# A change to a kernel

A Trainium2 kernel in raw Bass. Each change is traced through the code before it is run; then its result is given, and at the end why.

## The inputs

From the reference program:

~~~python
kernel_name = 'mk_gnn_resnorm_d1_gnn_r8_e7dcf2'
_drawn_inputs = setup_inputs
def setup_inputs(seed: int=0):
    np.random.seed(seed)
    _w = jnp.asarray
    def _rec_inputs():
        import jax
        import jax.numpy as jnp
        _gk = jax.random.key(seed)
        x = -0.0008691 + 1 * jax.random.normal(jax.random.fold_in(_gk, 1), (12500, 128), jnp.float32)
        src = jax.random.randint(jax.random.fold_in(_gk, 2), (400000,), 0, 12500, jnp.int32)
        dst = jax.random.randint(jax.random.fold_in(_gk, 3), (400000,), 0, 12500, jnp.int32)
        _o = jnp.argsort(dst, stable=True)
        src = src[_o]
        dst = dst[_o]
        edge_type_2 = jax.random.randint(jax.random.fold_in(_gk, 12), (400000,), 0, 2, jnp.int32)
        return (x, src, dst, edge_type_2)
    x, src, dst, edge_type_2 = _rec_inputs()
    def _L0_gnn_setup():
        import jax, jax.numpy as jnp
        import numpy as np
        IN_DIM = 128
        OUT_DIM = 128
        N_NODES = 1250
        N_EDGES = 80000
        key = jax.random.key(seed)
        ks = jax.random.split(key, 9)
        X = jax.random.normal(ks[0], (N_NODES, IN_DIM), dtype=jnp.float32)
        edge_index = jax.random.randint(ks[1], (2, N_EDGES), 0, N_NODES, dtype=jnp.int64)
        edge_types = jax.random.randint(ks[2], (N_EDGES,), 0, 2, dtype=jnp.int64)
        s = 1.0 / np.sqrt(IN_DIM)
        W_data = jax.random.uniform(ks[3], (OUT_DIM, IN_DIM), minval=-s, maxval=s, dtype=jnp.float32)
        b_data = jax.random.uniform(ks[4], (OUT_DIM,), minval=-s, maxval=s, dtype=jnp.float32)
        W_control = jax.random.uniform(ks[5], (OUT_DIM, IN_DIM), minval=-s, maxval=s, dtype=jnp.float32)
        b_control = jax.random.uniform(ks[6], (OUT_DIM,), minval=-s, maxval=s, dtype=jnp.float32)
        W_self = jax.random.uniform(ks[7], (OUT_DIM, IN_DIM), minval=-s, maxval=s, dtype=jnp.float32)
        b_self = jax.random.uniform(ks[8], (OUT_DIM,), minval=-s, maxval=s, dtype=jnp.float32)
        return {'X': X, 'edge_index': edge_index, 'edge_types': edge_types, 'W_data': W_data, 'b_data': b_data, 'W_control': W_control, 'b_control': b_control, 'W_self': W_self, 'b_self': b_self}
    _L0_gnn_all = _L0_gnn_setup()
    _L0_gnn_in = {k: v for k, v in _L0_gnn_all.items() if k in ('W_data', 'b_data', 'W_control', 'b_control', 'W_self', 'b_self')}
    del _L0_gnn_all
    return {'x': x, 'src': src, 'dst': dst, 'edge_type_2': edge_type_2, 'L0_gnn_W_data': _L0_gnn_in['W_data'], 'L0_gnn_b_data': _L0_gnn_in['b_data'], 'L0_gnn_W_control': _L0_gnn_in['W_control'], 'L0_gnn_b_control': _L0_gnn_in['b_control'], 'L0_gnn_W_self': _L0_gnn_in['W_self'], 'L0_gnn_b_self': _L0_gnn_in['b_self']}
def setup_inputs(seed=0):
    import zlib
    import numpy as np
    out = dict(_drawn_inputs(seed))
    spreads = {}
    factors = {'L0_gnn_b_self': 3.344}
    for name, (base, spread) in spreads.items():
        noise = np.random.default_rng([zlib.crc32(name.encode()), seed]).standard_normal(out[name].shape)
        drawn = base * np.exp(spread * noise) if base else spread * noise
        out[name] = jnp.asarray(drawn.astype(out[name].dtype))
    for name, factor in factors.items():
        out[name] = (out[name] * factor).astype(out[name].dtype)
    return out
~~~

## The kernel

This version passes the check below. Parts that the changes do not touch are left out, as marked.

~~~python
from collections import namedtuple
from contextlib import ExitStack
import numpy as np
import concourse.bass as bass
from concourse import mybir
F32 = mybir.dt.float32
F32R = mybir.dt.float32r
BF16 = mybir.dt.bfloat16
F16 = mybir.dt.float16
I32 = mybir.dt.int32
ALU = mybir.AluOpType
ACT = mybir.ActivationFunctionType
AX = mybir.AxisListType
P = 128
D = 128
GT = 5
WIN = 32
EPS = 1e-5
WIDE = 512
GROUP = 160
COLS = 2 * GROUP
NODES = 20
# ... lines 23 to 26 left out
TURNS = GROUP // NODES
DGROUPS = 40
DENSE = GROUP * DGROUPS
PASSES = 2 * DGROUPS
BATCHES = PASSES * TURNS
GATHER_0 = 1585
EPOCH = 8
EPOCH_NODES = 4 * 2 * GT * EPOCH
MARGIN = 64
SPAN = EPOCH_NODES + 2 * MARGIN + WIN
WIN_0 = 4 * GATHER_0 - MARGIN
KEY_TILES = 1620
EW = 64
PAIR = 2 * EW
# ... lines 41 to 47 stand in the diff
def gnn_resnorm(nc, x, src, dst, etype, w_data, b_data, w_ctrl, b_ctrl, w_self, b_self, out):
    N, _ = x.shape
    E, = src.shape
    TILES = E // P
    GROUPS = (TILES - GATHER_0) // GT
    PAIRS = GROUPS // 2
    EPOCHS = -(-PAIRS // EPOCH)
    KGROUPS = -(-DENSE // KNODES)
    XBLOCKS = -(-N // P)
    SIDE = XBLOCKS // 2 // TURNS * TURNS
    HALVES = (XBLOCKS - SIDE, SIDE)
    XCH = XBLOCKS // XB
# ... lines 60 to 65 stand in the diff
    slots = [0] + [TURNS * p + o for p in range(PASSES) for o in (3, 7)][:-1]
    gather_step = [slots[i * (len(slots) - 1) // (PAIRS - 1)] for i in range(PAIRS)]
    taken = set()
    def place(s):
        while s in taken:
            s += 1
        taken.add(s)
        return s
    sum_step = [place(s + 1) for s in gather_step]
    assert all(b == a + 1 for a, b in zip(gather_step, sum_step))
    def batch_of(g):
        nb = KBATCHES * g
        return 2 * TURNS * (nb // TURNS) + nb % TURNS
    def last_batch_of(g):
        nb = KBATCHES * g + KBATCHES - 1
        return 2 * TURNS * (nb // TURNS) + TURNS + nb % TURNS
    ptr_step, key_step = {}, {}
    for g in range(1, KGROUPS):
        ptr_step[g] = place(6 if g == 1 else max(batch_of(g) - 22, key_step[g - 1] + 4))
        key_step[g] = place(batch_of(g) - 5)
        assert key_step[g] < batch_of(g) - 2
        assert g < 2 or ptr_step[g] >= key_step[g - 1] + 4 and key_step[g] >= last_batch_of(g - 2) - 1
    def fin_step(G):
        return TURNS * (2 * G + 2) + TURNS - 1
# ... lines 90 to 94 left out
    for e in range(EPOCHS):
        base = WIN_0 + EPOCH_NODES * e
        n0 = max(base, DENSE)
        n1 = N if e == EPOCHS - 1 else base + EPOCH_NODES
        k = -(-(n1 - n0) // P)
        cut = [n0 + (n1 - n0) * i // k for i in range(k + 1)]
        end = sum_step[min(EPOCH * (e + 1), PAIRS) - 1]
# ... lines 102 to 107 left out
    assert TAIL == 4 and ends[0].dense and ends[1].dense and not any(v.dense for v in ends[2:])
    units = []
    for s, v in sorted((w for w in wanted if w not in tail_wanted), key=lambda w: w[0]):
        turn = place(max([s] + [u.turn + 1 for u in units[-1:]] + [u.out + 1 for u in units[-2:-1]]))
        first = max(turn + 1, units[-1].out + 1 if units else 0)
        gaps = [t for t in range(first, first + TURNS // 2) if t % TURNS == TURNS - 1 and t not in taken]
        units.append(v._replace(turn=turn, out=place(gaps[0] if gaps else first)))
    assert all(b.turn > a.out for a, b in zip(units, units[2:]))
    UNITS = len(units)
    last_of = {(v.n0 - WIN_0) // EPOCH_NODES: i for i, v in enumerate(units) if not v.dense}
    epoch_of = {i: e for e, i in last_of.items()}
    assert sorted(last_of) == list(range(EPOCHS - 1))
    turn_at = {v.turn: i for i, v in enumerate(units)}
    out_at = {v.out: i for i, v in enumerate(units)}
    assert len(turn_at) == UNITS and len(out_at) == UNITS
    for v in units:
        if not v.dense:
            e = (v.n0 - WIN_0) // EPOCH_NODES
            assert e + 2 >= EPOCHS or v.out + 2 < sum_step[EPOCH * (e + 2) - 1]
        else:
            assert v.out < fin_step(v.n0 // GROUP + 2), v
            assert v.out < key_step.get(v.n0 // KNODES + DEG_RING, BATCHES + TURNS)
    TURN_END = BATCHES + 3
    STEPS = max(max(taken) + 4, BATCHES + TURNS)
    assert max(v.out for v in units) < BATCHES + TURNS
    gather_at = {s: r for r, s in enumerate(gather_step)}
    sums_at = {s: r for r, s in enumerate(sum_step)}.get
    keys_at = {s: g for g, s in key_step.items()}.get
# ... lines 136 to 142 stand in the diff
        return s if 0 <= s < BATCHES else None
    def apply_at(s):
        return s - TURNS if TURNS <= s < BATCHES + TURNS else None
    def on_act(n, z):
        lasts = n // TURNS + (n % TURNS == TURNS - 1 and z == 1)
# ... lines 148 to 158 stand in the diff
        k, more = SIDE // TURNS, HALVES[0] - SIDE
        return list(range(k * r, k * r + k)) + [SIDE + i for i in range(more) if r == TURNS - more + i]
    job, jobs = {}, 2
    for s in range(STEPS):
        here = [k for k, f in (("keys", keys_at), ("ptr", ptr_at), ("sums", sums_at),
                               ("turn", turn_at.get), ("out", out_at.get))
                if f(s) is not None]
        assert len(here) <= 1, (s, here)
        if here:
            job[s] = jobs
            jobs += 1
# ... lines 170 to 172 left out
    def ptr_job(g):
        return 0 if g == 0 else job[ptr_step[g]]
    ctx = ExitStack()
    with ctx:
# ... lines 177 to 181 left out
        def sem(name):
            return ctx.enter_context(nc.semaphore(name))
# ... lines 184 to 190 left out
        x2_raw = under("x2_raw", [P, XBLOCKS, 2 * D])
        x2 = sb("x2", [P, XBLOCKS, 2 * D], F32R)
# ... lines 193 to 204 left out
        w_t = sb("w_t", [P, 3, D])
        bias3 = sb("bias3", [P, D])
# ... lines 207 to 226 left out
        std = sb("std", [P, 2])
        rstd = sb("rstd", [P, 2])
        shift = sb("shift", [P, 2])
        eps_t = sb("eps_t", [P, 1])
# ... lines 231 to 251 left out
        turned = cnt[:, 0:SIDE * COLS].rearrange("p (j c) -> p j c", j=TURNS)
        def counts(q, half):
            if half:
                return turned[:, :, 2 * NODES * q:2 * NODES * q + 2 * NODES]
            return cnt[:, COLS * q:COLS * q + COLS].rearrange("p (j c) -> p j c", j=TURNS)
# ... lines 257 to 264 left out
        iota_q, iota_p = iotas[:, 0:2 * XBLOCKS], iotas[:, 2 * XBLOCKS:2 * XBLOCKS + P]
# ... lines 266 to 283 left out
        assert O + GROUPS + 3 * D <= CELL
        K = KCOLS
# ... lines 286 to 290 left out
        b9_f = acc_1f[0:9, 7 * K:7 * K + D]
        b9_h = acc_1f[0:9, 7 * K + D:7 * K + D + D // 2].bitcast(BF16)
        assert 7 * K + D + D // 2 <= 2 * SPAN and 3 * K <= 3 * D
        acc_all = cnt_raw[:, 0:XBLOCKS * P]
# ... lines 295 to 307 left out
        apply_ps = psum("apply_ps")
        sum_ps = psum("sum_ps")
        misc = psum("misc")
        end_ps = [build_ps[1][:, 0:D], build_ps[1][:, WIDE:WIDE + D], build_ps[0][:, WIDE:WIDE + D],
                  apply_ps[:, 0:D]]
        HOT = slice(0, WIN)
        TABLES = slice(WIN, WIN + P + 2 * XBLOCKS)
        IOTA_N = slice(WIN + P + 2 * XBLOCKS, WIN + P + 2 * XBLOCKS + P // 2)
        hot_table = const_ps[:, HOT].bitcast(BF16)
        tables = const_ps[:, TABLES].bitcast(BF16).rearrange("p (w r) -> p w r", r=2)
        table_p = tables[:, 0:P, :]
        table_q = (tables[:, P:P + 2 * HALVES[0], :], tables[:, P + 2 * HALVES[0]:P + 2 * XBLOCKS, :])
        iota_n = const_ps[:, IOTA_N].bitcast(BF16)
        staged_c = start_hot[:, :, :].rearrange("p k n -> p (k n)")[:, 0:IOTA_N.stop]
        twice = staged_c[:, TABLES].bitcast(BF16).rearrange("p (w r) -> p w r", r=2)
        lists_loaded = [sem(f"lists_loaded{i}") for i in range(len(LISTS))]
# ... lines 324 to 329 stand in the diff
        win_loaded = [sem(f"win_loaded{i}") for i in range(2)]
        xu_loaded = [sem(f"xu_loaded{i}") for i in range(3)]
        iota_done = sem("iota_done")
        ident_zero = sem("ident_zero")
        ident_ready = sem("ident_ready")
        dve_step = sem("dve_step")
        act_step = sem("act_step")
        lists_ready = sem("lists_ready")
        lists_turned = sem("lists_turned")
        lists_stored = sem("lists_stored")
        weights_turned = sem("weights_turned")
        wt_ready = sem("wt_ready")
        dkeys_ready = sem("dkeys_ready")
        dkeys_written = sem("dkeys_written")
        tail_ready = sem("tail_ready")
# ... lines 345 to 352 left out
        rows_ready = sem("rows_ready")
# ... lines 354 to 399 left out
        src_k, dst_k, typ_k = (a[0:KEY_TILES * P].rearrange("(c p e) -> c p e", c=DKCH, p=P)
                               for a in (src, dst, etype))
        src_v, dst_v, typ_v = (a.rearrange("(t e) -> t e", e=P) for a in (src, dst, etype))
        key_flat = key_dram.rearrange("r w -> (r w)").rearrange("(c p e) -> c p e", c=DKCH, p=P)
        key0_flat = key0_dram.rearrange("r w -> (r w)").rearrange("(p e) -> p e", p=P)
        key1_flat = key1_dram.rearrange("r w -> (r w)").rearrange("(c p e) -> c p e", c=2, p=P)
        LATE_UNITS = -(-N // P)
        WINDOWS = -(-N // LW)
        assert WINDOWS * LW == XBLOCKS * P
# ... lines 409 to 414 left out
        KEY_STORES = key_stores(DKCH - 1)
        def late_rows(u):
            return min(P, N - u * P)
        @block.sync
        def _(sp):
            def load_lists(b):
                for k, view in enumerate((src_g, dst_g, typ_g)):
                    sp.dma_start(list_i[b][k][0:LISTS[b], :], view[b * P:b * P + LISTS[b], :]
# ... lines 423 to 430 left out
            def store_unit(i, n0, r):
                sp.wait_ge(out_ready, i + 1)
                sp.dma_start(out[n0:n0 + r, :], y_sb[0:r, i % 2, :]).then_inc(out_written[i % 2], 16)
            def load_dkeys(c):
                for k, view in enumerate((src_k, dst_k, typ_k)):
                    sp.dma_start(dk_in[c % 2][k], view[c, :, :]).then_inc(dkeys_loaded[c % 2], 16)
            def store_dkeys(c):
                sp.wait_ge(dkeys_ready, c + 1)
                if c == 0:
                    sp.dma_start(key0_flat, dk_f).then_inc(dkeys_written, 16)
# ... lines 441 to 446 stand in the diff
            for b in range(1, len(LISTS)):
                load_lists(b)
            for k, w in enumerate((w_self, w_data, w_ctrl)):
                sp.dma_start(w_nat[:, k, :], w).then_inc(weights_loaded, 16)
            sp.dma_start(base_i, dst_g[:, 0:1].rearrange("g o -> o g"), allow_slow_non_contiguous=True
# ... lines 452 to 471 stand in the diff
            for s in range(STEPS):
                g = ptr_at(s + 2)
                if g is not None and g + 1 < KGROUPS:
                    sp.wait_ge(win_taken, g + 1)
                    load_window(g + 1)
                if s - 3 in out_at:
                    i = out_at[s - 3]
                    if i + 3 < UNITS:
                        sp.wait_ge(y_ready, i + 1)
                        load_unit(i + 3, units[i + 3].n0, units[i + 3].r)
                    store_unit(i, units[i].n0, units[i].r)
                if s == TURN_END - 24:
                    sp.wait_ge(ptr_ready, KGROUPS)
                    sp.wait_ge(keys_ready, KGROUPS)
                    for j, v in enumerate(ends):
# ... lines 487 to 498 left out
            with sp.If(general > 0):
                for k, b in enumerate((b_data, b_ctrl)):
                    sp.dma_start((late_data, late_bias)[k], b.partition_broadcast(P)
                                 ).then_inc(late_bias_loaded, 16)
                with sp.Fori(0, TILES) as t:
                    sp.wait_ge(late_tile_done, t + 1)
                    for k, view in enumerate((src_v, dst_v, typ_v)):
# ... lines 506 to 519 left out
        def _(pool):
# ... lines 521 to 529 left out
            pool.iota(iota_q[:, 0:2 * HALVES[0]], pattern=[[XBLOCKS, 2], [1, HALVES[0]]], base=1,
                      channel_multiplier=0).then_inc(iota_done, 1)
            pool.iota(iota_q[:, 2 * HALVES[0]:2 * XBLOCKS], pattern=[[XBLOCKS, 2], [1, SIDE]], base=1 + HALVES[0],
                      channel_multiplier=0).then_inc(iota_done, 1)
            pool.iota(iota_p, pattern=[[1, P]], base=0, channel_multiplier=0).then_inc(iota_done, 1)
            pool.iota(iota_i, pattern=[[2, P]], base=0, channel_multiplier=0).then_inc(iota_done, 1)
            def gather_keys(g):
                pool.wait_ge(ptr_ready, g + 1)
                if g in (0, 1, 3):
                    pool.wait_ge(dkeys_written, key_stores(0 if g == 0 else 1 if g == 1 else DKCH - 1))
                pool.indirect_dma_start(
                    out=key_raw[:, :], out_offset=None, in_=keys_in(g),
                    in_offset=bass.IndirectOffsetOnAxis(ap=key_at[:, 0:1], axis=1),
                ).then_inc(keys_gathered, 16)
# ... lines 544 to 552 stand in the diff
                    slot = (2 * GT * ps + i) % SLOTS
                    col = (2 * ps + i % 2) * GT + i // 2
                    pool.indirect_dma_start(
                        out=rows[:, slot, 0:D], out_offset=None, in_=x,
                        in_offset=bass.IndirectOffsetOnAxis(ap=src_t[:, col:col + 1], axis=0),
                    ).then_inc(gathered[slot], 16)
                    if ps == 0 and i == 1:
                        gather_keys(0)
                if ps in key_round:
                    gather_keys(key_round[ps])
            pool.wait_ge(flag_ready, 1)
            general = pool.value_load(flag[0:1, 0:1], min_val=0, max_val=1)
            with pool.If(general > 0):
                pool.iota(iota_late, pattern=[[1, LW]], base=0, channel_multiplier=0).then_inc(iota_done, 1)
                with pool.Fori(0, TILES) as t:
                    pool.wait_ge(late_loaded, (t + 1) * 48)
                    pool.sem_inc(late_turn, 1)
                    pool.indirect_dma_start(
                        out=late_x, out_offset=None, in_=x,
                        in_offset=bass.IndirectOffsetOnAxis(ap=late_i[:, 0:1], axis=0),
                    ).then_inc(late_gathered, 16)
        @block.tensor
        def _(pe):
# ... lines 576 to 585 stand in the diff
                    last.then_inc(lists_turned, 1)
            def starts_to_rows(g):
                pe.wait_ge(starts_ready, g + 1)
                pe.matmul(misc[:, 0:131], start_hot[:, 1, 0:P], win_f[:, :], start=True, stop=True
# ... lines 590 to 602 stand in the diff
                    pe.wait_ge(sg_ready, ps)
                for i in range(2 * GT):
                    g, j = i % 2, i // 2
                    slot = (2 * GT * ps + i) % SLOTS
                    pe.wait_ge(gathered[slot], 16 * (ps // AHEAD + 1))
                    part, st = slice(64 * g, 64 * g + 64), g * GT + j
                    last = pe.matmul(sum_ps[part, 0:D + 1], hot[:, st, :], rows[:, slot, 0:D + 1],
                                     start=(j == 0), stop=(j == GT - 1))
                last.then_inc(rows_used, 1)
            def build(n):
                s, H = QUADS * (n % 2), HALVES[n // TURNS % 2]
                pe.wait_ge(onehot_ready, n + 1)
                for z in range(2):
                    if n and z and n % TURNS == 0:
                        pe.wait_ge(last_moved, n // TURNS)
                    elif n:
                        pe.wait_ge(evacuated, on_act(n - 1, z))
                    if n == 0:
                        pe.wait_ge(lists_stored, 2 * len(LISTS))
# ... lines 622 to 629 left out
            def apply(a):
                t, r = divmod(a, TURNS)
                G, half = divmod(t, 2)
                blocks = [half * HALVES[0] + q for q in dense_rows(r, half)]
                if r == 0:
                    pe.wait_ge(evacuated, on_act(TURNS * t + TURNS - 1, 0))
# ... lines 636 to 638 left out
                if G == 0:
                    pe.wait_ge(x2_ready, max(blocks) // XB + 1)
                sums = apply_ps[:, 0:COLS].rearrange("p (j c) -> p j c", j=TURNS)
                for b in blocks:
                    for k in range(2):
                        last = pe.matmul(sums, x2[:, b, D * k:D * k + D], counts(b - half * HALVES[0], half),
                                         start=(b == 0 and k == 0), stop=(r == TURNS - 1 and half == 1
                                                                          and b == blocks[-1] and k == 1))
                last.then_inc(applied, 1)
            def turn_sums(ps):
                pe.wait_ge(sg_ready, ps + 1)
# ... lines 650 to 671 left out
            def dense_out(v, o, xt):
                pe.wait_ge(fin_taken, (v.n0 + v.r - 1) // GROUP + 1)
                pe.matmul(o, xt, w_t[:, 0, :], start=True, stop=False)
                for t in range(2):
                    pe.matmul(o, fin[:, t, v.c0:v.c0 + v.r], w_t[:, 1 + t, :], start=False, stop=False)
                a = v.n0 % (DEG_RING * KNODES)
                return pe.matmul(o, fin_deg[:, a:a + v.r], bias9[:, :], start=False, stop=True)
            def sparse_out(v, o, xt):
                pe.matmul(o, xt, w_t[:, 0, :], start=True, stop=False)
                for t in range(2):
                    pe.matmul(o, acc[:, v.buf, t, v.c0:v.c0 + v.r], w_t[:, 1 + t, :], start=False, stop=False)
                return pe.matmul(o, acc_deg[:, v.buf, v.c0:v.c0 + v.r], bias3[:, :], start=False, stop=True)
            def unit_out(i):
                v = units[i]
                pe.wait_ge(wt_ready, 1)
# ... lines 687 to 695 stand in the diff
                if batch_at(s) is not None:
                    build(batch_at(s))
                if s in gather_at:
                    gather_sums(gather_at[s])
                if s in job:
                    pe.wait_ge(misc_free, job[s])
                if keys_at(s) is not None:
                    turn_keys(keys_at(s))
                if ptr_at(s) is not None:
                    starts_to_rows(ptr_at(s))
                if s == TURN_END:
# ... lines 707 to 709 left out
                if s in turn_at:
                    turn_x(turn_at[s])
# ... lines 712 to 714 left out
            for j, v in enumerate(ends):
# ... lines 716 to 727 left out
            with pe.If(general > 0):
                with pe.Fori(0, TILES) as t:
# ... lines 730 to 732 left out
                    pe.matmul(apply_ps[:, 0:2 * D], late_xt, w_t[:, 1:3, :].rearrange("p k d -> p (k d)"),
# ... lines 734 to 739 left out
                for u in range(LATE_UNITS):
# ... lines 741 to 746 left out
                    pe.matmul(apply_ps[0:r, 0:D], x_t[:, 1, 0:r], w_t[:, 0, :], start=True, stop=False)
                    pe.matmul(apply_ps[0:r, 0:D], acc_all[:, u * P:u * P + r], ident[:, :],
                              start=False, stop=False)
                    pe.matmul(apply_ps[0:r, 0:D], acc_deg[:, 0, 0:r], bias3[:, :], start=False, stop=True
                              ).then_inc(late_both_ready, 1)
        @block.scalar
        def _(act):
            def store_lists(b):
                k = LISTS[b]
                for f, to in enumerate((src_t, key_t)):
                    act.wait_ge(lists_turned, 2 * b + f + 1)
                    o = to[:, b * P * GT:(b * P + k) * GT].rearrange("p (g j) -> p j g", j=GT)
# ... lines 759 to 768 stand in the diff
                               ).then_inc(hi_ready, 1)
            def take_sums(ps):
                act.wait_ge(rows_used, ps + 1)
                if ps:
                    act.wait_ge(misc_full, job[sum_step[ps - 1]] + 1)
                act.activation(sg[:, :], sum_ps[:, 0:D + 1], ACT.Copy).then_inc(act_step, 1)
                act.wait_ge(act_step, ps + 1)
                act.activation(zg, t_mask[:, :], ACT.Copy, scale=sg[:, D:D + 1]).then_inc(sg_ready, 1)
            def evacuate(n):
                t, r = divmod(n, TURNS)
                H = HALVES[t % 2]
                if t:
                    act.wait_ge(applied, TURNS * (t - 1) + r + 1)
                for z in range(1 if r == TURNS - 1 else 2):
# ... lines 783 to 785 left out
                    act.activation(o, i.rearrange("p h (m b) -> p b h m", b=H), ACT.Copy
                                   ).then_inc(evacuated, 1)
            def take_keys(g):
                act.activation(key_pq[:, g % 2, :, :].rearrange("p k q -> p (k q)"), misc[:, 0:2 * P], ACT.Copy)
                o = KNODES * (g % DEG_RING)
                degrees = misc[0:9, 2 * P:4 * P].rearrange("p (h q) -> p q h", h=2)[:, 0:KNODES // 2, :]
                act.activation(fin_deg[0:9, o:o + KNODES].rearrange("p (q h) -> p q h", h=2), degrees, ACT.Copy
                               ).then_inc(misc_free, 1)
            def take_x(i):
                act.activation(x_t[:, i % 2, 0:units[i].r], misc[:, 0:units[i].r], ACT.Copy
                               ).then_inc(misc_free, 1)
            def deviate(i, r):
                act.wait_ge(mv_ready, i + 1)
                act.activation(std[0:r, i % 2:i % 2 + 1], mv[0:r, i % 2, 1:2], ACT.Sqrt, bias=eps_t[0:r, 0:1]
                               ).then_inc(std_ready, 1)
            def normalise(i, r):
                act.wait_ge(scales_ready, i + 1)
# ... lines 803 to 821 stand in the diff
                if batch_at(s) is not None:
                    evacuate(batch_at(s))
                if s in gather_at:
                    take_sums(gather_at[s])
                if keys_at(s) is not None or s in turn_at:
                    act.wait_ge(misc_full, job[s] + 1)
                if keys_at(s) is not None:
                    take_keys(keys_at(s))
                if s in turn_at:
                    take_x(turn_at[s])
                if s - 1 in out_at:
# ... lines 833 to 835 left out
                if s == TURN_END + 1:
                    act.wait_ge(end_turned, 1)
                    for j, v in enumerate(ends):
                        last = act.activation(end_xt[:, j, 0:v.r], build_ps[0][:, j * P:j * P + v.r], ACT.Copy)
                    last.then_inc(end_xt_ready, 1)
            act.wait_ge(end_mv_ready, 1)
            act.activation(end_std, end_mv[:, :, 1], ACT.Sqrt, bias=eps_t[:, 0:1]).then_inc(end_std_ready, 1)
# ... lines 843 to 849 left out
            with act.If(general > 0):
                with act.Fori(0, TILES) as t:
                    act.wait_ge(late_turned, t + 1)
                    act.activation(late_xt, misc[:, 0:P], ACT.Copy).then_inc(late_xt_ready, 1)
                act.wait_ge(late_added, TILES * WINDOWS)
                for u in range(LATE_UNITS):
                    i = UNITS + u
                    r = late_rows(u)
                    act.wait_ge(late_turned, TILES + u + 1)
                    act.activation(x_t[:, 1, 0:r], misc[:, 0:r], ACT.Copy).then_inc(late_xt_ready, 1)
                    deviate(i, r)
                    normalise(i, r)
        @block.vector
        def _(dve):
            steps = [0]
            def step(ins):
# ... lines 866 to 873 stand in the diff
            dve.memset(acc_deg[:, :, :], 1.0)
            dve.memset(deg_c[:, :, :], 1.0)
            dve.memset(bias3[:, :], 0.0).then_inc(dve_step, 1)
            dve.memset(win_f[:, 130:131], 1.0)
            dve.memset(deg_all[:, :], 1.0)
            steps[0] += 1
            step(dve.memset(x2_raw[:, XBLOCKS - 1, D:2 * D], 0.0))
            dve.sem_inc(tail_ready, 1)
            dve.memset(acc[:, 0, :, :], 0.0)
            dve.memset(acc_deg[0:2, 0, :], 0.0)
# ... lines 884 to 889 left out
            dve.tensor_single_scalar(part_i[:, 5:6], part_i[:, 4:5], 9, ALU.logical_shift_right)
            dve.tensor_single_scalar(part_i[:, 7:8], part_i[:, 3:4], 1, ALU.bitwise_and)
            step(dve.tensor_single_scalar(low[:, 0:1], part_i[:, 1:2], float(EPOCH_NODES), ALU.mult))
            dve.tensor_scalar(low[:, 1:2], low[:, 0:1], float(WIN_0 + SPAN - WIN), None, ALU.add)
            step(dve.tensor_scalar(low[:, 0:1], low[:, 0:1], float(WIN_0), None, ALU.add))
            def prepare_lists(b):
                k = LISTS[b]
                back = -float(EPOCH_NODES * (P // (2 * EPOCH)) * b)
                s_i, d_i, t_i = list_i[b]
                s_f, k_f, r_f = list_f
# ... lines 900 to 906 stand in the diff
                step(dve.tensor_scalar(r_f[0:k, :], d_i[0:k, :], back, base_p[0:k, b, 1:2], ALU.add, ALU.subtract))
                dve.scalar_tensor_tensor(out=k_f[0:k, :], in0=t_i[0:k, :], scalar=0.5,
                                         in1=r_f[0:k, :], op0=ALU.mult, op1=ALU.add).then_inc(lists_ready, 1)
            prepare_lists(0)
            dve.wait_ge(iota_done, 7)
            dve.tensor_single_scalar(staged_c[:, HOT].bitcast(BF16), hot_i, 0.5, ALU.mult)
            dve.tensor_copy(staged_c[:, IOTA_N].bitcast(BF16), iota_i)
            twice_p, twice_q = twice[:, 0:P, :], twice[:, P:P + 2 * XBLOCKS, :]
            for r in range(2):
                dve.tensor_copy(twice_p[:, :, r], iota_p)
# ... lines 917 to 919 left out
            def make_hot(ps):
                if ps:
                    dve.wait_ge(rows_used, ps)
                if ps == 0:
                    dve.wait_ge(lists_stored, 2)
                elif 2 * ps % P == 0:
                    dve.wait_ge(lists_stored, 2 * (2 * ps // P + 1))
                keys = key_t[:, 2 * GT * ps:2 * GT * ps + 2 * GT]
# ... lines 928 to 931 left out
            def prepare_dense_keys(c):
                s_i, d_i, t_i = dk_in[c % 2]
# ... lines 934 to 938 left out
                step(dve.tensor_single_scalar(dk_p, s_i, P - 1, ALU.bitwise_and))
                dve.tensor_copy(kf[:, :, 0], dk_p)
                step(dve.tensor_single_scalar(s_i, s_i, 7, ALU.logical_shift_right))
                dve.scalar_tensor_tensor(out=kf[:, :, 1], in0=t_i, scalar=float(XBLOCKS), in1=s_i,
# ... lines 943 to 949 left out
            dve.tensor_scalar(ptr[:, 1, 0:1], part_f[:, 0:1], KNODES // 2 - 0.5, -4.0 * N, ALU.is_gt, ALU.mult)
# ... lines 951 to 983 left out
            def prepare_keys(g):
                dve.wait_ge(keys_gathered, 16 * (g + 1))
                if g:
                    dve.wait_ge(misc_free, key_job(g - 1) + 1)
                raw = key_raw[:, :].rearrange("p (e k) -> p k e", k=3)
                dve.tensor_scalar(ok_even, raw[:, 2, 0:EW], -float(KNODES * g), nodes[:, 0:1], ALU.add, ALU.is_equal)
                step(dve.tensor_scalar(ok_odd, raw[:, 2, :], -float(KNODES * g), nodes[:, 1:2], ALU.add, ALU.is_equal))
                dve.tensor_copy(key_n[:, 0, 0, :], raw[:, 0, 0:EW])
                dve.tensor_tensor(key_odd[:, 0, :], raw[:, 0, :], ok_odd, ALU.mult)
                step(dve.scalar_tensor_tensor(out=key_odd[:, 1, :], in0=raw[:, 1, :], scalar=1.0, in1=ok_odd,
                                              op0=ALU.add, op1=ALU.mult))
                dve.scalar_tensor_tensor(out=key_n[:, 1, 0, :], in0=raw[:, 1, 0:EW], scalar=1.0, in1=ok_even,
                                         op0=ALU.add, op1=ALU.mult)
                dve.tensor_reduce(deg_new[:, 0:1], ok_even, AX.X, ALU.add)
                dve.tensor_reduce(deg_new[:, 1:2], ok_odd, AX.X, ALU.add)
                step(dve.tensor_tensor(key_n[:, :, 1, :], key_odd[:, :, 0:EW], key_odd[:, :, EW:PAIR], ALU.add))
                step(dve.tensor_single_scalar(key_ctrl, key_n[:, 1, :, :], XBLOCKS + 0.5, ALU.is_gt))
                step(dve.tensor_reduce(deg_1[:, :], key_ctrl, AX.X, ALU.add))
                ctrl = deg_1[:, :].unsqueeze(2).to_broadcast([P, 2, 3])
                both = deg_new[:, :].unsqueeze(2).to_broadcast([P, 2, 3])
                dve.tensor_copy(deg_c[:, :, 3:6], ctrl)
                dve.tensor_tensor(deg_c[:, :, 0:3], both, ctrl, ALU.subtract).then_inc(keys_ready, 1)
                if KNODES * (g + 1) > DENSE:
                    dve.wait_ge(keys_ready, g + 1)
                    step(dve.scalar_tensor_tensor(out=deg_new[:, :], in0=nodes, scalar=float(DENSE - KNODES * g),
                                                  in1=deg_new[:, :], op0=ALU.is_lt, op1=ALU.mult))
                dve.tensor_tensor(deg_ok[:, :], deg_ok[:, :], deg_new[:, :], ALU.add)
            def make_onehots(n):
                nb = TURNS * (n // (2 * TURNS)) + n % TURNS
                half, s = n // TURNS % 2, QUADS * (n % 2)
# ... lines 1014 to 1027 left out
            def move_last(n):
                t, r = divmod(n, TURNS)
                if t:
                    dve.wait_ge(applied, TURNS * t)
# ... lines 1032 to 1036 left out
            def take_fin(G):
                dve.wait_ge(applied, 2 * TURNS * (G + 1))
                o = fin[:, :, GROUP * (G % 2):GROUP * (G % 2) + GROUP]
                dve.tensor_copy(o.rearrange("p t (b i h) -> p t b i h", i=QUADS, h=2),
                                apply_ps[:, 0:COLS].rearrange("p (b h i t) -> p t b i h", h=2, i=QUADS, t=2)
                                ).then_inc(fin_taken, 1)
            def split_bias():
                dve.wait_ge(bias9_loaded, 48)
                step(dve.tensor_copy(b9_h, b9_f))
                dve.tensor_scalar(bias9[0:9, :], b9_h, pick9[0:9, 0:1], None, ALU.mult)
                step(dve.tensor_tensor(b9_f, b9_f, b9_h, ALU.subtract))
                for k in (1, 2):
                    step(dve.tensor_copy(b9_h, b9_f))
                    last = dve.scalar_tensor_tensor(out=bias9[0:9, :], in0=b9_h, scalar=pick9[0:9, k:k + 1],
                                                    in1=bias9[0:9, :], op0=ALU.mult, op1=ALU.add)
                    if k == 1:
                        step(dve.tensor_tensor(b9_f, b9_f, b9_h, ALU.subtract))
                last.then_inc(bias9_ready, 1)
            def split_lo(c):
                dve.wait_ge(hi_ready, c + 1)
                dve.tensor_tensor(x2[:, c * XB:c * XB + XB, D:2 * D], x2_raw[:, c * XB:c * XB + XB, D:2 * D],
                                  x2f[:, c * XB:c * XB + XB, 0:D], ALU.subtract).then_inc(x2_ready, 1)
            def add_sums(ps):
                e = ps // EPOCH
                bases = [dve.value_load(off_i[:, 2 * ps + g:2 * ps + g + 1], min_val=0, max_val=SPAN - WIN)
                         for g in range(2)]
                dve.wait_ge(misc_full, job[sum_step[ps]] + 1)
                for g, base in enumerate(bases):
                    if ps or g:
                        dve.wait_ge(acc_step, 2 * ps + g)
# ... lines 1067 to 1071 left out
                dve.wait_ge(acc_step, 2 * ps + 2)
# ... lines 1073 to 1087 left out
            def scales(i, r):
                dve.wait_ge(std_ready, i + 1)
                step(dve.reciprocal(rstd[0:r, i % 2:i % 2 + 1], std[0:r, i % 2:i % 2 + 1]))
# ... lines 1091 to 1093 left out
            def take_out(i):
                v = units[i]
                dve.wait_ge(misc_full, job[v.out] + 1)
                if i >= 2:
                    dve.wait_ge(out_written[i % 2], 16 * (i // 2))
                residual(i, v.r, misc, i % 3)
                dve.sem_inc(misc_free, 1)
                if i in epoch_of:
                    e = epoch_of[i]
                    skip = max(DENSE - WIN_0 - EPOCH_NODES * e, 0)
# ... lines 1104 to 1123 stand in the diff
                    take_fin(fin_at[s])
                if batch_at(s) is not None and s % TURNS == TURNS - 1:
                    move_last(s)
                if batch_at(s + 2) is not None:
                    make_onehots(s + 2)
                if split_at(s) is not None:
                    split_lo(split_at(s))
                if sums_at(s) is not None:
                    add_sums(sums_at(s))
                if ptr_at(s) is not None:
                    take_starts(ptr_at(s))
                if s in out_at:
                    take_out(out_at[s])
                if s in gather_at and gather_at[s] + 1 < PAIRS:
                    make_hot(gather_at[s] + 1)
                if s in epoch_at:
                    next_epoch(epoch_at[s])
                if s - 2 in out_at:
                    scales(out_at[s - 2], units[out_at[s - 2]].r)
                if ptr_at(s + 4) is not None:
                    find_starts(ptr_at(s + 4))
                if keys_at(s + 3) is not None:
# ... lines 1146 to 1152 stand in the diff
            e, rest = EPOCHS - 1, N - WIN_0 - EPOCH_NODES * (EPOCHS - 1)
            step(dve.tensor_reduce(deg_sum[:, e:e + 1], acc_deg[0:2, e % 2, 0:rest], AX.X, ALU.add))
            dve.tensor_reduce(deg_all[:, 2:3], deg_ok[:, :], AX.X, ALU.add)
            step(dve.tensor_reduce(deg_all[0:2, 0:1], deg_sum[:, :], AX.X, ALU.add))
            dve.sem_inc(total_ready, 1)
            for j in range(TAIL):
                dve.wait_ge(end_summed, j + 1)
                r = ends[j].r
                step(dve.scalar_tensor_tensor(out=end_y[0:r, j, :], in0=end_ps[j][0:r, :], scalar=0.0,
                                              in1=end_x[0:r, j, :], op0=ALU.max, op1=ALU.add))
                step(dve.bn_stats(end_stats[0:r, j, :], end_y[0:r, j, :]))
# ... lines 1164 to 1178 left out
            with dve.If(general > 0):
# ... lines 1180 to 1186 left out
                with dve.Fori(0, TILES) as t:
# ... lines 1188 to 1194 left out
                    dve.tensor_tensor(late_both[:, 0:D], apply_ps[:, 0:D], late_data, ALU.add)
                    dve.tensor_tensor(late_both[:, D:2 * D], apply_ps[:, D:2 * D], late_bias, ALU.add
# ... lines 1197 to 1217 left out
                for u in range(LATE_UNITS):
# ... lines 1219 to 1221 left out
                    residual(i, late_rows(u), apply_ps, 1)
# ... lines 1223 to 1239 left out
~~~

## The check

Each version is built for the chip and then run in the instruction-level simulator with its race detector on. The run must end, and the outputs must be finite and agree with the reference within bounds. A version can fail by a data race, a semaphore race, a deadlock, NaN or inf, wrong values, a read of memory that it has not written, or a refusal by the build. The simulator fills memory that was never written with NaN and refuses most reads of bytes that still belong to an earlier tile.

## Change 1, to the kernel above

~~~diff
--- before.py
+++ after.py
@@ -41,7 +41,7 @@
 SLOTS = 20
 AHEAD = 2
 XB = 7
-FIRST_X = 4
+FIRST_X = 2
 DKCH = 15
 DEG_RING = 4
 Unit = namedtuple("Unit", "n0 r turn out dense buf c0")
@@ -60,6 +60,7 @@
     XLAST = N - (XBLOCKS - 1) * P
     KCOLS = KEY_TILES // DKCH
     LISTS = [min(P, GROUPS - b * P) for b in range(-(-GROUPS // P))]
+    assert len(LISTS) == 3
     assert (TILES - GATHER_0) % (2 * GT) == 0 and XBLOCKS % XB == 0 and DENSE > WIN_0
     assert 2 * QUADS * HALVES[0] <= WIDE and DENSE + 4 * NODES <= 4 * KEY_TILES
     assert KEY_TILES % DKCH == 0 and SLOTS == AHEAD * 2 * GT
@@ -136,7 +137,7 @@
     ptr_at = {s: g for g, s in ptr_step.items()}.get
     fin_at = {fin_step(G): G for G in range(DGROUPS)}
     epoch_at = {sum_step[EPOCH * (e + 1) - 1] + 1: e for e in range(EPOCHS - 1)}
-    key_round = {min(r for r in range(PAIRS) if gather_step[r] >= s + (6 if g == 1 else 11)): g
+    key_round = {min(r for r in range(PAIRS) if gather_step[r] >= s + (2 if g == 1 else 9)): g
                  for g, s in ptr_step.items()}
     assert len(key_round) == KGROUPS - 1
     def batch_at(s):
@@ -148,11 +149,10 @@
         return 2 * n + z + 1 - lasts
     def split_at(s):
         return FIRST_X + s if s < XCH - FIRST_X else None
-    def dkeys_at(s):
-        if s == 1:
-            return 1
-        c = s - TURNS + 2
-        return c if 2 <= c < DKCH else None
+    dkey_step = {1: 1}
+    dkey_step.update((TURNS + c, c) for c in range(2, DKCH))
+    dkeys_at = dkey_step.get
+    assert len(dkey_step) == DKCH - 1 and max(dkey_step) < min(turn_at)
     def dense_rows(r, half):
         if half:
             return list(range(r, SIDE, TURNS))
@@ -324,6 +324,7 @@
         bases_loaded = sem("bases_loaded")
         dkeys_loaded = [sem(f"dkeys_loaded{i}") for i in range(2)]
         weights_loaded = sem("weights_loaded")
+        bias3_loaded = sem("bias3_loaded")
         x_loaded = [sem(f"x_loaded{i}") for i in range(XCH)]
         bias9_loaded = sem("bias9_loaded")
         bias9_ready = sem("bias9_ready")
@@ -441,6 +442,14 @@
                 if c < 2:
                     sp.dma_start(key1_flat[c, :, :], dk_f).then_inc(dkeys_written, 16)
                 sp.dma_start(key_flat[c, :, :], dk_f).then_inc(dkeys_written, 16)
+            def load_x(c):
+                full = XB if c < XCH - 1 else XB - 1
+                rows_c = x[c * XB * P:(c * XB + full) * P, :].rearrange("(b p) d -> p b d", p=P)
+                sp.dma_start(x2_raw[:, c * XB:c * XB + full, D:2 * D], rows_c).then_inc(x_loaded[c], 16)
+                if c == XCH - 1:
+                    sp.wait_ge(tail_ready, 1)
+                    sp.dma_start(x2_raw[0:XLAST, XBLOCKS - 1, D:2 * D], x[(XBLOCKS - 1) * P:N, :]
+                                 ).then_inc(x_loaded[c], 16)
             load_lists(0)
             load_dkeys(0)
             load_window(0)
@@ -452,20 +461,20 @@
                          ).then_inc(bases_loaded, 16)
             load_dkeys(1)
             store_dkeys(0)
-            sp.wait_ge(tail_ready, 1)
-            sp.dma_start(x2_raw[0:XLAST, XBLOCKS - 1, D:2 * D], x[(XBLOCKS - 1) * P:N, :]
-                         ).then_inc(x_loaded[XCH - 1], 16)
-            for k, b in enumerate((b_data, b_ctrl, b_self)):
-                sp.dma_start(bias3[k:k + 1, :], b.rearrange("(o d) -> o d", o=1)).then_inc(weights_loaded, 16)
-            load_dkeys(2)
+            load_x(0)
             sp.wait_ge(win_taken, 1)
             load_window(1)
+            load_dkeys(2)
+            for c in range(1, XCH):
+                load_x(c)
+            sp.wait_ge(tail_ready, 1)
+            for k, b in enumerate((b_data, b_ctrl, b_self)):
+                sp.dma_start(bias3[k:k + 1, :], b.rearrange("(o d) -> o d", o=1)).then_inc(bias3_loaded, 16)
+                sp.dma_start(b9_f[3 * k:3 * k + 3, :], b.partition_broadcast(3)).then_inc(bias9_loaded, 16)
             for c in range(1, DKCH):
                 store_dkeys(c)
                 if c + 2 < DKCH:
                     load_dkeys(c + 2)
-            for k, b in enumerate((b_data, b_ctrl, b_self)):
-                sp.dma_start(b9_f[3 * k:3 * k + 3, :], b.partition_broadcast(3)).then_inc(bias9_loaded, 16)
             sp.wait_ge(dkeys_written, KEY_STORES)
             for i in range(3):
                 load_unit(i, units[i].n0, units[i].r)
@@ -544,9 +553,9 @@
             pool.wait_ge(rows_ready, 1)
             for ps in range(PAIRS):
                 if ps == 0:
-                    pool.wait_ge(lists_stored, 2)
+                    pool.wait_ge(lists_stored, 1)
                 if ps * 2 % P == 0 and ps > 0:
-                    pool.wait_ge(lists_stored, 2 * (ps * 2 // P + 1))
+                    pool.wait_ge(lists_stored, 2 * (ps * 2 // P) + 1)
                 if ps >= AHEAD:
                     pool.wait_ge(rows_used, ps - AHEAD + 1)
                 for i in range(2 * GT):
@@ -576,10 +585,10 @@
             def turn_lists(b):
                 k = LISTS[b]
                 bank = (build_ps[0], build_ps[1])
-                pe.wait_ge(lists_ready, b + 1)
-                if b:
-                    pe.wait_ge(lists_stored, 2 * b)
                 for f in range(2):
+                    pe.wait_ge(lists_ready, 2 * b + f + 1)
+                    if b:
+                        pe.wait_ge(lists_stored, 2 * b - 1 + f)
                     for j in range(GT):
                         last = pe.transpose(bank[f][:, j * P:j * P + k],
                                             list_f[f][0:k, j * P:(j + 1) * P], ident[0:k, 0:k])
@@ -590,13 +599,12 @@
                           ).then_inc(misc_full, 1)
             pe.wait_ge(ident_ready, 1)
             turn_lists(0)
-            pe.wait_ge(weights_loaded, 16 * 6)
+            starts_to_rows(0)
+            pe.wait_ge(weights_loaded, 16 * 3)
             for k in range(3):
                 last = pe.transpose(apply_ps[:, k * D:(k + 1) * D], w_nat[:, k, :], ident[:, :])
             last.then_inc(weights_turned, 1)
-            starts_to_rows(0)
-            for b in range(1, len(LISTS)):
-                turn_lists(b)
+            turn_lists(1)
             def gather_sums(ps):
                 pe.wait_ge(hot_ready, ps + 1)
                 if ps:
@@ -687,9 +695,12 @@
                 out_of = dense_out if v.dense else sparse_out
                 if v.dense:
                     pe.wait_ge(bias9_ready, 1)
+                else:
+                    pe.wait_ge(bias3_loaded, 48)
                 out_of(v, misc[0:v.r, 0:D], x_t[:, i % 2, 0:v.r]).then_inc(misc_full, 1)
             pe.wait_ge(misc_free, 1)
             turn_keys(0)
+            turn_lists(2)
             for s in range(STEPS):
                 if apply_at(s) is not None:
                     apply(apply_at(s))
@@ -759,10 +770,6 @@
                     i = build_ps[f][:, 0:GT * P].rearrange("p (j g) -> p j g", j=GT)
                     act.activation(o[:, 0:4, :], i[:, 0:4, 0:k], ACT.Copy)
                     act.activation(o[:, 4, :], i[:, 4, 0:k], ACT.Copy).then_inc(lists_stored, 1)
-            def load_x(c):
-                full = XB if c < XCH - 1 else XB - 1
-                rows_c = x[c * XB * P:(c * XB + full) * P, :].rearrange("(b p) d -> p b d", p=P)
-                act.dma_start(x2_raw[:, c * XB:c * XB + full, D:2 * D], rows_c).then_inc(x_loaded[c], 16)
             def split_hi(c):
                 act.wait_ge(x_loaded[c], 16 if c < XCH - 1 else 32)
                 act.activation(x2[:, c * XB:c * XB + XB, 0:D], x2_raw[:, c * XB:c * XB + XB, D:2 * D], ACT.Copy
@@ -803,19 +810,19 @@
                 act.activation(y_sb[0:r, i % 2, :], y_sb[0:r, i % 2, :], ACT.Identity,
                                bias=shift[0:r, i % 2:i % 2 + 1], scale=rstd[0:r, i % 2:i % 2 + 1]
                                ).then_inc(out_ready, 1)
-            for c in range(XCH):
-                load_x(c)
+            act.wait_ge(rows_ready, 1)
+            act.activation(std[:, 0:1], eps_t[:, 0:1], ACT.Sqrt)
             store_lists(0)
-            for c in range(FIRST_X):
-                split_hi(c)
-                if c == 1:
-                    act.wait_ge(weights_turned, 1)
-                    act.activation(w_t[:, :, :].rearrange("p k d -> p (k d)"), apply_ps[:, 0:3 * D],
-                                   ACT.Copy).then_inc(wt_ready, 1)
-                if c == 2 or c == 3:
-                    store_lists(c - 1)
+            act.wait_ge(weights_turned, 1)
+            act.activation(w_t[:, :, :].rearrange("p k d -> p (k d)"), apply_ps[:, 0:3 * D], ACT.Copy
+                           ).then_inc(wt_ready, 1)
+            split_hi(0)
+            store_lists(1)
             act.wait_ge(misc_full, key_job(0) + 1)
             take_keys(0)
+            store_lists(2)
+            for c in range(1, FIRST_X):
+                split_hi(c)
             for s in range(STEPS):
                 if split_at(s) is not None:
                     split_hi(split_at(s))
@@ -866,8 +873,8 @@
                 ins.then_inc(dve_step, 1)
                 steps[0] += 1
                 dve.wait_ge(dve_step, steps[0])
+            dve.memset(eps_t[:, :], EPS)
             dve.memset(rows[:, :, D:D + 1], 1.0).then_inc(rows_ready, 1)
-            dve.memset(eps_t[:, :], EPS)
             dve.memset(deg_ok[:, :], 0.0)
             dve.memset(fin_deg[:, :], 0.0)
             dve.memset(bias9[:, :], 0.0)
@@ -900,7 +907,7 @@
                 dve.wait_ge(lists_loaded[b], 48)
                 if b:
                     dve.wait_ge(lists_turned, 2 * b)
-                dve.tensor_copy(s_f[0:k, :], s_i[0:k, :])
+                dve.tensor_copy(s_f[0:k, :], s_i[0:k, :]).then_inc(lists_ready, 1)
                 step(dve.tensor_single_scalar(base_p[0:k, b, 0:1], d_i[0:k, 0:1], back, ALU.add))
                 step(dve.tensor_scalar(base_p[0:k, b, 1:2], base_p[0:k, b, 0:1], low[0:k, 0:1], low[0:k, 1:2],
                                        ALU.max, ALU.min))
@@ -1104,20 +1111,18 @@
                     dve.tensor_reduce(deg_sum[:, e:e + 1], acc_deg[0:2, e % 2, skip:EPOCH_NODES], AX.X, ALU.add)
                 moments(i, v.r)
             take_starts(0)
+            prepare_lists(1)
             make_hot(0)
             dve.wait_ge(bases_loaded, 16)
             step(dve.tensor_tensor(base_f, base_i, low_i, ALU.subtract))
             step(dve.tensor_scalar(off_i, base_f, 0.0, float(SPAN - WIN), ALU.max, ALU.min))
             dve.wait_ge(ident_ready, 1)
             dve.tensor_copy(ident16[:, :], ident[:, :])
-            prepare_lists(1)
-            split_lo(0)
-            split_lo(1)
+            prepare_keys(0)
             prepare_lists(2)
-            prepare_keys(0)
             make_onehots(0)
             make_onehots(1)
-            for c in range(2, FIRST_X):
+            for c in range(FIRST_X):
                 split_lo(c)
             for s in range(STEPS):
                 if s in fin_at:
@@ -1146,7 +1151,7 @@
                     prepare_keys(keys_at(s + 3))
                 if dkeys_at(s) is not None:
                     prepare_dense_keys(dkeys_at(s))
-                if s == 2 * TURNS + 4:
+                if s == 2 * TURNS - 4:
                     split_bias()
             dve.wait_ge(misc_free, JOBS)
             dve.memset(end_mv, 1.0)
~~~

### Trace

1. The diff in order.
 - FIRST_X goes from 4 to 2, and an assert requires three lists.
 - key_round offsets go from 6/11 to 2/9.
 - dkey_step puts chunk 1 at step 1 and chunk c at 8+c.
 - A new semaphore bias3_loaded is added.
 - load_x moves from ACT to SP. The bias3 and b9_f loads and load_dkeys(2) are reordered.
 - Pool waits for odd lists_stored counts.
 - turn_lists waits per list f (build_ps[0] and build_ps[1]).
 - PE start: starts_to_rows(0) comes before the weights, turn_lists(2) goes after turn_keys(0), and weights_loaded is 48.
 - unit_out waits on bias3_loaded in the sparse case.
 - ACT start is reordered with a dummy Sqrt into std. The eps_t memset moves before rows_ready.
 - lists_ready gets two increments per list.
 - DVE start is reordered, and split_bias moves from step 20 to step 12.

2. Sizes. TILES = 3125, GROUPS = 1540/5 = 308 and PAIRS = 154. LISTS = [128, 128, 52], so the new assert holds. XBLOCKS = 98, XCH = 14, SIDE = 48, HALVES = (50, 48).

3. Can the doubled lists_ready be met too early? DVE increments after `tensor_copy(s_f...)` and after k_f, reaching 1,2 / 3,4 / 5,6. PE waits `2 * b + f + 1`, that is 1,2 / 3,4 / 5,6. Transpose f=0 reads list_f[0] = s_f and f=1 reads list_f[1] = k_f. DVE overwrites both only after `lists_turned >= 2 * b`, so both transposes of list b-1 are over. The pairing is exact.

4. Can PE write a bank that ACT still reads? For b=1, f=0, the wait is lists_stored 1, so ACT has left build_ps[0]; f=1 waits for 2. For b=2 the waits are 3 and 4. While ACT reads build_ps[1], PE can only write build_ps[0], which is other banks. `build(0)` still waits for `2 * len(LISTS)` = 6, which covers the late turn_lists(2).

5. Pool reads only src_t. store_lists stores src_t at odd counts: 1, 3, 5. Pool waits 1 at ps 0, 2*1+1 = 3 at ps 64, and 5 at ps 128. DVE make_hot reads key_t and keeps 2, 4, 6. No half is read early.

6. Does the start form a cycle?
 - PE: lists 0, starts 0 (misc_full 1), weights, list 1, keys 0 (misc_full 2), list 2.
 - DVE: take_starts(0), list 1 after lists_turned 2, make_hot(0) after lists_stored 2, prepare_keys(0), list 2 after lists_turned 4, onehots.
 - ACT: list 0, weights, split_hi(0), list 1, keys 0, list 2, split_hi(1).
 - Pool: the first two gathers of round 0, then gather_keys(0), which needs ptr_ready 1 and the chunk 0 store.
 - SP: store_dkeys(0) needs only DVE's first chunk; then x chunk 0, win_taken 1, and x chunks 1 to 13 with tail_ready, set early by DVE.
 Each wait points to something earlier on the other queue, so no cycle appears.

7. The last x chunk gets 6 blocks plus the 84-row tail, two DMAs of 16, and split_hi waits 32. tail_ready follows the step on the memset of the tail block. No other load touches that block.

8. Does dense work find its x split? split_at gives 2+s for s = 0..11. apply(0) at step 8 needs x2_ready 1. At step 15, block 49 needs 8, and ten chunks are split by step 7. At step 16, r=0 of the second half reaches block 90 and needs 13; chunk 12 is at step 10. Chunk 13 at step 11 serves r=7. All are earlier.

9. dkeys: c = 2..14 take steps 10..22; the first dense fin_step is 23, and the new assert demands 22 < min(turn_at). load_dkeys(2) reuses dk_in[0] after SP waited for dkeys_ready 1. load_dkeys(c+2) follows store_dkeys(c). Chunk 1 is prepared at step 1, and SP reaches store_dkeys(1) with nothing later from DVE needed. The counts agree.

10. key_round: ptr_step[1] is 6, since sums sit at 1, 4, 8, 12. The round with gather_step >= 8 is r = 3 at step 11. It needs rows_used 2, from step 3. gather_keys(1) needs ptr_ready 2 (step 6) and chunk 1. Later keys move earlier or keep their round (ptr+9), still after their ptr step. Does this overwrite key_raw under prepare_keys(g-1)? That runs at key_step[g-1]-3, and ptr_step[g] >= key_step[g-1]+4, so ptr_ready orders it on DVE. For g=1, prepare_keys(0) is before the loop.

11. Biases. bias3 was zeroed by a DVE memset before tail_ready, and SP waits tail_ready before loading it. Its three DMAs give 48, and the sparse unit waits 48. PE is in order, so ends after an earlier sparse unit are covered. weights_loaded 48 now counts the three matrices only. b9_f begins at column 7*K = 756 of acc_1f and ends at 948 <= 960 with SPAN = 480. It is issued before the chunks, and split_bias at step 12 waits bias9_loaded 48. Epoch 1 sums come near step 32, well after both step 12 and step 22.

12. The dummy Sqrt reads eps_t. The eps_t memset precedes the rows memset that increments rows_ready on the in-order Vector queue. It writes std[:,0:1]; deviate(0) writes it later on the same ACT queue and the DVE reader follows std_ready. Before DVE gives the mv_ready that deviate(0) waits for, it has waited for lists_stored of later ACT work, and the Trainium skill has ACT strict FIFO, so the order holds. Bias and shapes are legal.

13. The move of turn_lists(2) behind turn_keys(0) drops an indirect order: DVE's make_onehots(0) may now run while PE still transposes list_f. That matters only if list_f shares bytes with the one-hot buffers. The allocation and view lines (193 to 204 and 266 to 283 among them) and the waits in make_onehots are left out, so this stays an open risk and not a finding.

14. Weights in apply_ps are read by ACT before its evacuations; apply(0) waits `evacuated` from later ACT work, so that bank is ordered. misc is freed by take_starts(0) before turn_keys(0), via `misc_free` 1.

15. Weighing: every printed count matches and no cycle shows. The riskiest new access is PE's transpose of list 2 into build_ps just before build(0), closed by `pe.wait_ge(lists_stored, 2 * len(LISTS))`. The remaining doubt is hidden aliasing of the list scratch. The forecast is a pass.

Verdict before the run: it passes the check (chance of passing: 69 in 100).

### Result

The version deadlocked.

~~~text
DeadlockException: Deadlock detected!
simulate(): machine quiescent with 7 timeline(s) still parked — deadlock:
  Core 0: DVE waits for SP, SP waits for DVE.
  The program has branches, so an instruction said to be still to come may never run.
  Core 0: DVE is stuck at I-41016 (TensorScalarPtr, kernel.py:972): win_loaded0 (Sem124) is 32 and must be >= 64. SP I-176 (DMACopy, kernel.py:427) would add 16, but comes 4 instructions after I-170, where SP is stuck; 25 more instructions would add to it.
  Core 0: SP is stuck at I-170 (DMACopy, kernel.py:444): dkeys_ready (Sem139) is 14 and must be >= 15. DVE I-41032 (TensorScalarPtr, kernel.py:949) would add 1, but comes 11 instructions after I-41016, where DVE is stuck.
  Core 0: PE is stuck at I-7087 (EventSemaphore, just before kernel.py:652): last_moved (Sem177) is 2 and must be >= 3. DVE I-41037 (TensorCopy, kernel.py:1043) would add 1, but comes 14 instructions after I-41016, where DVE is stuck; 77 more instructions would add to it.
  Core 0: ACT is stuck at I-35302 (EventSemaphore, just before kernel.py:793): applied (Sem178) is 16 and must be >= 17. PE I-7099 (Matmult, kernel.py:652) would add 1, but comes 12 instructions after I-7087, where PE is stuck; 623 more instructions would add to it.
  Core 0: PL is stuck at I-1450 (RegisterMove, just before kernel.py:564): rows_used (Sem171) is 7 and must be >= 8. PE I-7259 (Matmult, kernel.py:617) would add 1, but comes 150 instructions after I-7087, where PE is stuck; 146 more instructions would add to it.
~~~

## Trying a fix

DVE is stuck in `find_starts`: win_loaded0 is 32 and must be >= 64, so it wants window 2. SP issues that window only in its `STEPS` loop, at s = ptr_step[1] - 2 = 4, behind `store_dkeys(14)`. There SP waits for dkeys_ready >= 15, which stands at 14. Chunk 13 is prepared at step 21, after `find_starts` in that step's order, so the stop is at step 22, where `find_starts` precedes `prepare_dense_keys(14)`. Hence ptr_step[2] is 26. The line `(TURNS + c, c)` set it off: chunk 14 used to come at step 14 + TURNS - 2 = 20. PE, ACT and Pool only follow. Chunk 14 must be prepared before step 22; the step formula is the place, because SP's order then stays whole. The other printed chunk waits show no such cycle.

~~~diff
--- before.py
+++ after.py
@@ -151,5 +151,5 @@
         return FIRST_X + s if s < XCH - FIRST_X else None
     dkey_step = {1: 1}
-    dkey_step.update((TURNS + c, c) for c in range(2, DKCH))
+    dkey_step.update((TURNS + c - 2, c) for c in range(2, DKCH))
     dkeys_at = dkey_step.get
     assert len(dkey_step) == DKCH - 1 and max(dkey_step) < min(turn_at)
~~~

Chunks 2 to 14 now take steps 8 to 20, so SP leaves its chunk loop and can load window 2 before DVE asks for it at step 22. Steps stay distinct, and the assert against `min(turn_at)` only gains room. Chunk 2's load is issued before the x loads, and each later one follows the store two chunks back. The new risk is a fault after step 22 that the deadlock hid, such as shared scratch on left-out lines. A pass is likely. Chance of passing: 85 in 100.

The patched version passed the check.

The pass confirms the order of chunk 14 and `find_starts`. The patched version was not run on a chip. The patch cures the fault by taking back only the two-step delay of chunks 2 to 14; one step would do by the arithmetic. "Chunk 2's load is issued before the x loads" is false: `load_x(0)` precedes `load_dkeys(2)`. Naming window 2 rests on left-out bodies. The assert still omits `ptr_step[2] - 4`.

## Why change 1 failed

The rule: two queues stop for good when each waits for an increment that stands behind the other's wait. Before the change, `c = s - TURNS + 2` put the last chunk, at step 20, ahead of the search of window 2 at step 22, and no printed assert guarded that. A chip would hang too (not run), since both queues issue in this order; the Trainium skill's page on debugging hangs lists unsatisfiable semaphore waits as a cause.

The trace in hindsight. Step 9 stopped short. It computed steps 10 to 22 correctly, then stated, also correctly, "SP reaches store_dkeys(1) with nothing later from DVE needed" and "The counts agree". That tested the first trip of SP's loop, not the last, and compared step 22 only with `fin_step` and `min(turn_at)`. Of what else DVE needs from SP by step 22, the bias load was looked at, in step 11, and window 2 was not.

Step 6 looked for a cycle only at the start, and step 10 treated `ptr_step` without visiting `find_starts` or `load_window(g + 1)`. Apart from the fault, step 11 has a false number: `b9_f` ends at column 884, and 948 is where `b9_h` ends.

The printed code shows the order of the calls; the body of `find_starts` is left out, so its wait on win_loaded0 is inferred from the message, which names a left-out line, and from the order of the calls. KBATCHES is not printed either, but 12 gives `batch_of(2)` = 48 and 48 - 22 = 26, which fits. Step 15's forecast of a pass is false, and its "no cycle shows" rested on a partial search. The aliasing doubt in step 13 was not what failed, and the patched version passed with that part of the change unaltered.

To carry over. When a change delays the producer of a queue's prologue loop, take the loop's last trip and list every increment which that queue brings about only afterwards. Then check that the producing engine waits for none of them, directly or through another queue, before its last production, including calls earlier in the same step.
